# Scratch cells for the wait-carrying Pool instructions in the segment-max phase

A Trainium2 kernel in raw Bass, reviewed for correctness before it was run.

## The reference

~~~python
import numpy as np
import jax
import jax.numpy as jnp
def _softmax(x, axis=-1):
    return jax.nn.softmax(x, axis=axis)
def _gelu(x):
    return jax.nn.gelu(x, approximate=True)
def _silu(x):
    return jax.nn.silu(x)
def _sigmoid(x):
    return jax.nn.sigmoid(x)
def _layernorm(x, axis=-1, eps=1e-05):
    m = jnp.mean(x, axis=axis, keepdims=True)
    v = jnp.var(x, axis=axis, keepdims=True)
    return (x - m) / jnp.sqrt(v + eps)
def _scatter_add(tgt, idx, src, axis=0):
    return tgt.at[idx].add(src)
def _segment_sum(src, seg, n):
    return jax.ops.segment_sum(src, seg, n)
kernel_name = 'mk_gps_d1_gnn_r32_ae7279'
def setup_inputs(seed: int=0):
    np.random.seed(seed)
    _w = jnp.asarray
    def _rec_inputs():
        import jax
        import jax.numpy as jnp
        _gk = jax.random.key(seed)
        x = -8.776e-05 + 1 * jax.random.normal(jax.random.fold_in(_gk, 1), (3125, 256), jnp.float32)
        src = jax.random.randint(jax.random.fold_in(_gk, 2), (50000,), 0, 3125, jnp.int32)
        dst = jnp.minimum((3125 * jax.random.uniform(jax.random.fold_in(_gk, 3), (50000,)) ** 2.0).astype(jnp.int32), 99999)
        _o = jnp.argsort(dst, stable=True)
        src = src[_o]
        dst = dst[_o]
        return (x, src, dst)
    x, src, dst = _rec_inputs()
    def _L0_gnn_setup():
        import jax, jax.numpy as jnp
        import numpy as np
        N = 625
        E = 10000
        D_IN = 256
        HID = 64
        HEADS = 4
        D_OUT = 256
        EPS = 1e-05
        SLOPE = 0.2
        def _gat(x, src, dst, W, a_src, a_dst, b, heads, ch, concat):
            n = x.shape[0]
            h = (x @ W).reshape(n, heads, ch)
            es = (h * a_src).sum(-1)
            ed = (h * a_dst).sum(-1)
            e = jax.nn.leaky_relu(es[src] + ed[dst], SLOPE)
            m = jax.ops.segment_max(e, dst, num_segments=n)
            w = jnp.exp(e - m[dst])
            den = jax.ops.segment_sum(w, dst, num_segments=n)
            alpha = w / den[dst]
            msg = h[src] * alpha[:, :, None]
            out = jax.ops.segment_sum(msg, dst, num_segments=n)
            out = out.reshape(n, heads * ch) if concat else out.mean(axis=1)
            return out + b
        def _layernorm(x, g, b):
            mu = x.mean(-1, keepdims=True)
            v = ((x - mu) ** 2).mean(-1, keepdims=True)
            return (x - mu) * jax.lax.rsqrt(v + EPS) * g + b
        key = jax.random.key(seed)
        ks = jax.random.split(key, 10)
        def glorot(k, shape):
            fan_in, fan_out = (shape[0], int(np.prod(shape[1:])))
            s = np.sqrt(2.0 / (fan_in + fan_out)).astype(np.float32)
            return jax.random.normal(k, shape, dtype=jnp.float32) * s
        x = jax.random.normal(ks[0], (N, D_IN), dtype=jnp.float32)
        edge_index = jax.random.randint(ks[1], (2, E), 0, N, dtype=jnp.int64)
        return {'x': x, 'edge_index': edge_index, 'W1': glorot(ks[2], (D_IN, HEADS * HID)), 'a1_src': glorot(ks[3], (HEADS, HID)), 'a1_dst': glorot(ks[4], (HEADS, HID)), 'b1': jnp.zeros((HEADS * HID,), jnp.float32), 'ln_g': jnp.ones((HEADS * HID,), jnp.float32), 'ln_b': jnp.zeros((HEADS * HID,), jnp.float32), 'W2': glorot(ks[5], (HEADS * HID, D_OUT)), 'a2_src': glorot(ks[6], (1, D_OUT)), 'a2_dst': glorot(ks[7], (1, D_OUT)), 'b2': jnp.zeros((D_OUT,), jnp.float32)}
    _L0_gnn_all = _L0_gnn_setup()
    _L0_gnn_in = {k: v for k, v in _L0_gnn_all.items() if k in ('W1', 'a1_src', 'a1_dst', 'b1', 'ln_g', 'ln_b', 'W2', 'a2_src', 'a2_dst', 'b2')}
    del _L0_gnn_all
    def _L0_mix_setup():
        import jax, jax.numpy as jnp
        import numpy as np
        B, N, C = (8, 256, 256)
        HEADS, DH, KR = (8, 32, 4)
        INNER = HEADS * DH
        FF = 4 * C
        EPS = 1e-05
        def layernorm(x, g, b):
            mu = jnp.mean(x, axis=-1, keepdims=True)
            var = jnp.mean((x - mu) ** 2, axis=-1, keepdims=True)
            return (x - mu) * jax.lax.rsqrt(var + EPS) * g + b
        key = jax.random.key(seed)
        ks = jax.random.split(key, 16)
        s = 0.02
        return {'x': jax.random.normal(ks[0], (B, N, C), jnp.float32), 'ln1_g': jnp.ones((C,), jnp.float32), 'ln1_b': jnp.zeros((C,), jnp.float32), 'Wx': jax.random.normal(ks[1], (C, INNER), jnp.float32) * s, 'bx': jnp.zeros((INNER,), jnp.float32), 'Wq': jax.random.normal(ks[2], (DH, KR), jnp.float32) * s, 'Wk': jax.random.normal(ks[3], (DH, KR), jnp.float32) * s, 'Wv': jax.random.normal(ks[4], (DH, DH), jnp.float32) * s, 'Wo': jax.random.normal(ks[5], (INNER, C), jnp.float32) * s, 'bo': jnp.zeros((C,), jnp.float32), 'ln2_g': jnp.ones((C,), jnp.float32), 'ln2_b': jnp.zeros((C,), jnp.float32), 'W1': jax.random.normal(ks[6], (C, FF), jnp.float32) * s, 'b1': jnp.zeros((FF,), jnp.float32), 'W2': jax.random.normal(ks[7], (FF, C), jnp.float32) * s, 'b2': jnp.zeros((C,), jnp.float32)}
    _L0_mix_all = _L0_mix_setup()
    _L0_mix_in = {k: v for k, v in _L0_mix_all.items() if k in ('ln1_g', 'ln1_b', 'Wx', 'bx', 'Wq', 'Wk', 'Wv', 'Wo', 'bo', 'ln2_g', 'ln2_b', 'W1', 'b1', 'W2', 'b2')}
    del _L0_mix_all
    def _L0_ffn_setup():
        import jax, jax.numpy as jnp
        import numpy as np
        D_MODEL = 256
        EXPERT_DIM = 512
        NUM_EXPERTS = 8
        TOP_K = 2
        SEQ_LEN = 64
        BATCH = 2
        key = jax.random.key(seed)
        ks = jax.random.split(key, 8)
        s = 0.02
        x = jax.random.normal(ks[0], (SEQ_LEN, BATCH, D_MODEL), dtype=jnp.float32)
        Wg = jax.random.normal(ks[1], (D_MODEL, NUM_EXPERTS), dtype=jnp.float32) * s
        bg = jax.random.normal(ks[2], (NUM_EXPERTS,), dtype=jnp.float32) * s
        bias = jnp.zeros((NUM_EXPERTS,), dtype=jnp.float32)
        W1 = jax.random.normal(ks[3], (NUM_EXPERTS, D_MODEL, EXPERT_DIM), dtype=jnp.float32) * s
        b1 = jax.random.normal(ks[4], (NUM_EXPERTS, EXPERT_DIM), dtype=jnp.float32) * s
        W2 = jax.random.normal(ks[5], (NUM_EXPERTS, EXPERT_DIM, D_MODEL), dtype=jnp.float32) * s
        b2 = jax.random.normal(ks[6], (NUM_EXPERTS, D_MODEL), dtype=jnp.float32) * s
        return {'x': x, 'Wg': Wg, 'bg': bg, 'bias': bias, 'W1': W1, 'b1': b1, 'W2': W2, 'b2': b2}
    _L0_ffn_all = _L0_ffn_setup()
    _L0_ffn_in = {k: v for k, v in _L0_ffn_all.items() if k in ('Wg', 'bg', 'bias', 'W1', 'b1', 'W2', 'b2')}
    del _L0_ffn_all
    return {'x': x, 'src': src, 'dst': dst, 'L0_gnn_W1': _L0_gnn_in['W1'], 'L0_gnn_a1_src': _L0_gnn_in['a1_src'], 'L0_gnn_a1_dst': _L0_gnn_in['a1_dst'], 'L0_gnn_b1': _L0_gnn_in['b1'], 'L0_gnn_ln_g': _L0_gnn_in['ln_g'], 'L0_gnn_ln_b': _L0_gnn_in['ln_b'], 'L0_gnn_W2': _L0_gnn_in['W2'], 'L0_gnn_a2_src': _L0_gnn_in['a2_src'], 'L0_gnn_a2_dst': _L0_gnn_in['a2_dst'], 'L0_gnn_b2': _L0_gnn_in['b2'], 'L0_mix_ln1_g': _L0_mix_in['ln1_g'], 'L0_mix_ln1_b': _L0_mix_in['ln1_b'], 'L0_mix_Wx': _L0_mix_in['Wx'], 'L0_mix_bx': _L0_mix_in['bx'], 'L0_mix_Wq': _L0_mix_in['Wq'], 'L0_mix_Wk': _L0_mix_in['Wk'], 'L0_mix_Wv': _L0_mix_in['Wv'], 'L0_mix_Wo': _L0_mix_in['Wo'], 'L0_mix_bo': _L0_mix_in['bo'], 'L0_mix_ln2_g': _L0_mix_in['ln2_g'], 'L0_mix_ln2_b': _L0_mix_in['ln2_b'], 'L0_mix_W1': _L0_mix_in['W1'], 'L0_mix_b1': _L0_mix_in['b1'], 'L0_mix_W2': _L0_mix_in['W2'], 'L0_mix_b2': _L0_mix_in['b2'], 'L0_ffn_Wg': _L0_ffn_in['Wg'], 'L0_ffn_bg': _L0_ffn_in['bg'], 'L0_ffn_bias': _L0_ffn_in['bias'], 'L0_ffn_W1': _L0_ffn_in['W1'], 'L0_ffn_b1': _L0_ffn_in['b1'], 'L0_ffn_W2': _L0_ffn_in['W2'], 'L0_ffn_b2': _L0_ffn_in['b2']}
def reference(x, src, dst, L0_gnn_W1, L0_gnn_a1_src, L0_gnn_a1_dst, L0_gnn_b1, L0_gnn_ln_g, L0_gnn_ln_b, L0_gnn_W2, L0_gnn_a2_src, L0_gnn_a2_dst, L0_gnn_b2, L0_mix_ln1_g, L0_mix_ln1_b, L0_mix_Wx, L0_mix_bx, L0_mix_Wq, L0_mix_Wk, L0_mix_Wv, L0_mix_Wo, L0_mix_bo, L0_mix_ln2_g, L0_mix_ln2_b, L0_mix_W1, L0_mix_b1, L0_mix_W2, L0_mix_b2, L0_ffn_Wg, L0_ffn_bg, L0_ffn_bias, L0_ffn_W1, L0_ffn_b1, L0_ffn_W2, L0_ffn_b2):
    import jax
    import jax.numpy as jnp
    def _L0_gnn_ref(x, edge_index, W1, a1_src, a1_dst, b1, ln_g, ln_b, W2, a2_src, a2_dst, b2):
        import jax, jax.numpy as jnp
        import numpy as np
        N = 625
        E = 10000
        D_IN = 256
        HID = 64
        HEADS = 4
        D_OUT = 256
        EPS = 1e-05
        SLOPE = 0.2
        def _gat(x, src, dst, W, a_src, a_dst, b, heads, ch, concat):
            n = x.shape[0]
            h = (x @ W).reshape(n, heads, ch)
            es = (h * a_src).sum(-1)
            ed = (h * a_dst).sum(-1)
            e = jax.nn.leaky_relu(es[src] + ed[dst], SLOPE)
            m = jax.ops.segment_max(e, dst, num_segments=n)
            w = jnp.exp(e - m[dst])
            den = jax.ops.segment_sum(w, dst, num_segments=n)
            alpha = w / den[dst]
            msg = h[src] * alpha[:, :, None]
            out = jax.ops.segment_sum(msg, dst, num_segments=n)
            out = out.reshape(n, heads * ch) if concat else out.mean(axis=1)
            return out + b
        def _layernorm(x, g, b):
            mu = x.mean(-1, keepdims=True)
            v = ((x - mu) ** 2).mean(-1, keepdims=True)
            return (x - mu) * jax.lax.rsqrt(v + EPS) * g + b
        loops = jnp.arange(N, dtype=edge_index.dtype)
        src = jnp.concatenate([edge_index[0], loops])
        dst = jnp.concatenate([edge_index[1], loops])
        h = _gat(x, src, dst, W1, a1_src, a1_dst, b1, HEADS, HID, True)
        h = jax.nn.relu(_layernorm(h, ln_g, ln_b))
        out = _gat(h, src, dst, W2, a2_src, a2_dst, b2, 1, D_OUT, False)
        return out
    def _L0_mix_ref(x, ln1_g, ln1_b, Wx, bx, Wq, Wk, Wv, Wo, bo, ln2_g, ln2_b, W1, b1, W2, b2):
        import jax, jax.numpy as jnp
        import numpy as np
        B, N, C = (8, 256, 256)
        HEADS, DH, KR = (8, 32, 4)
        INNER = HEADS * DH
        FF = 4 * C
        EPS = 1e-05
        def layernorm(x, g, b):
            mu = jnp.mean(x, axis=-1, keepdims=True)
            var = jnp.mean((x - mu) ** 2, axis=-1, keepdims=True)
            return (x - mu) * jax.lax.rsqrt(var + EPS) * g + b
        b, n, c = x.shape
        h = layernorm(x, ln1_g, ln1_b)
        xm = h @ Wx + bx
        xm = xm.reshape(b, n, HEADS, DH).transpose(0, 2, 1, 3)
        q = jax.nn.softmax(xm @ Wq, axis=-1)
        k = jax.nn.softmax(xm @ Wk, axis=-2)
        v = xm @ Wv
        kv = jnp.einsum('bhnr,bhnd->bhrd', k, v)
        qkv = jnp.einsum('bhnr,bhrd->bhnd', q, kv)
        attn = qkv.transpose(0, 2, 1, 3).reshape(b, n, INNER) @ Wo + bo
        fx = attn + x
        h2 = layernorm(fx, ln2_g, ln2_b)
        m = jax.nn.gelu(h2 @ W1 + b1, approximate=False) @ W2 + b2
        return m + fx
    def _L0_ffn_ref(x, Wg, bg, bias, W1, b1, W2, b2):
        import jax, jax.numpy as jnp
        import numpy as np
        D_MODEL = 256
        EXPERT_DIM = 512
        NUM_EXPERTS = 8
        TOP_K = 2
        SEQ_LEN = 64
        BATCH = 2
        x_flat = x.reshape(-1, D_MODEL)
        gate_logits = x_flat @ Wg + bg + bias
        topk_vals, topk_idx = jax.lax.top_k(gate_logits, TOP_K)
        topk_w = jax.nn.softmax(topk_vals, axis=-1)
        combine = (jax.nn.one_hot(topk_idx, NUM_EXPERTS, dtype=x.dtype) * topk_w[..., None]).sum(axis=1)
        h = jax.nn.relu(jnp.einsum('td,edh->teh', x_flat, W1) + b1)
        y = jnp.einsum('teh,ehd->ted', h, W2) + b2
        out = jnp.einsum('ted,te->td', y, combine)
        return out.reshape(x.shape)
    edge_index = jnp.stack([src, dst])
    xn = _layernorm(x, axis=-1)
    x = x + _L0_gnn_ref(xn, edge_index, L0_gnn_W1, L0_gnn_a1_src, L0_gnn_a1_dst, L0_gnn_b1, L0_gnn_ln_g, L0_gnn_ln_b, L0_gnn_W2, L0_gnn_a2_src, L0_gnn_a2_dst, L0_gnn_b2) + _L0_mix_ref(xn[None], L0_mix_ln1_g, L0_mix_ln1_b, L0_mix_Wx, L0_mix_bx, L0_mix_Wq, L0_mix_Wk, L0_mix_Wv, L0_mix_Wo, L0_mix_bo, L0_mix_ln2_g, L0_mix_ln2_b, L0_mix_W1, L0_mix_b1, L0_mix_W2, L0_mix_b2)[0]
    x = x + _L0_ffn_ref(_layernorm(x, axis=-1)[None], L0_ffn_Wg, L0_ffn_bg, L0_ffn_bias, L0_ffn_W1, L0_ffn_b1, L0_ffn_W2, L0_ffn_b2)[0]
    return x
_drawn_inputs = setup_inputs
def setup_inputs(seed=0):
    import zlib
    import numpy as np
    out = dict(_drawn_inputs(seed))
    spreads = {'L0_gnn_b1': (0.0, 0.394),
     'L0_gnn_ln_g': (1.0, 0.6),
     'L0_gnn_ln_b': (0.0, 0.8),
     'L0_gnn_b2': (0.0, 0.551),
     'L0_mix_ln1_g': (1.0, 0.6),
     'L0_mix_ln1_b': (0.0, 0.8),
     'L0_mix_bx': (0.0, 0.8),
     'L0_mix_bo': (0.0, 0.611),
     'L0_mix_ln2_g': (1.0, 0.6),
     'L0_mix_ln2_b': (0.0, 2.0),
     'L0_mix_b1': (0.0, 1.444),
     'L0_mix_b2': (0.0, 0.589),
     'L0_ffn_bias': (0.0, 1.553)}
    factors = {'L0_gnn_a2_dst': 22.804,
     'L0_mix_Wx': 8.0,
     'L0_mix_Wq': 8.0,
     'L0_mix_Wk': 8.0,
     'L0_mix_Wv': 8.0,
     'L0_mix_Wo': 8.0,
     'L0_ffn_bg': 64.0,
     'L0_ffn_b1': 64.0,
     'L0_ffn_b2': 28.733,
     'L0_gnn_a1_dst': 6.838,
     'L0_gnn_a2_src': 4.574,
     'L0_ffn_Wg': 7.771,
     'L0_ffn_W1': 6.476,
     'L0_ffn_W2': 5.126}
    for name, (base, spread) in spreads.items():
        noise = np.random.default_rng([zlib.crc32(name.encode()), seed]).standard_normal(out[name].shape)
        drawn = base * np.exp(spread * noise) if base else spread * noise
        out[name] = jnp.asarray(drawn.astype(out[name].dtype))
    for name, factor in factors.items():
        out[name] = (out[name] * factor).astype(out[name].dtype)
    return out
~~~

## The kernel before

This version failed with a data race:

~~~text
RaceCondition: Single-core race (core 0)
WRITE(pool_scratch_m_7) without proper synchronization with prior op WRITE(pool_scratch_m_7) which is Pool instruction #705, but this WRITE is only synchronized with Pool instructions through #704.
Prior Instruction I-1826 :  PL TensorTensor wait:S[fetched_1]>=1 out=[dt.float32@pool_scratch_m_7_set:[[2, 1], [1, 1]]] in=[dt.float32@ones_0_set:[[128, 1], [1, 1]], dt.float32@ones_0_set:[[128, 1], [1, 1]]] op=AluOpType.add 
Current Instruction I-1843 :  PL TensorTensor wait:S[fetched_1]>=R[Pool_tmp_1840] out=[dt.float32@pool_scratch_m_7_set:[[2, 1], [1, 1]]] in=[dt.float32@ones_0_set:[[128, 1], [1, 1]], dt.float32@ones_0_set:[[128, 1], [1, 1]]] op=AluOpType.add 
~~~

Parts that the change does not touch are left out, as marked.

~~~python
from contextlib import ExitStack, contextmanager
import concourse.bass as bass
from concourse import mybir
F32 = mybir.dt.float32
I32 = mybir.dt.int32
U32 = mybir.dt.uint32
ALU = mybir.AluOpType
ACT = mybir.ActivationFunctionType
AX = mybir.AxisListType
P = 128
N, C, E = 3125, 256, 50000
NT = -(-N // P)
NP = NT * P
LAST = N - (NT - 1) * P
LOOPS = 625
CC = C // P
HEADS1, HID = 4, C // 4
MH, DH, KR = 8, 32, 4
FF = 4 * C
FM = FF // P
EX, ED = 8, 512
FE = ED // P
EPS = 1e-5
SLOPE = 0.2
HALF = 4
EC = -(-E // (P * 2 * HALF)) * 2 * HALF
BATCH = 4
TILES = -(-(E // P + NT) // (2 * BATCH)) * 2 * BATCH
NB = TILES // BATCH
DEPTH = 4
assert NB % DEPTH == 0
TT = TILES + BATCH
TR = TT // 4
SLOTS = TT * P
PAD_DST = NP + P - 1
FAR = float(1 << 22)
# ... lines 37 to 63 left out
def build(nc, a, out):
    with ExitStack() as top:
        phases = iter(range(99))
        def alloc(stack):
            n = next(phases)
            return lambda name, shape, dt=F32: stack.enter_context(nc.sbuf_tensor(f"{name}_{n}", shape, dt))
        def sems(stack):
            taken = []
            def sem(name):
                taken.append(nc.alloc_semaphore(name=name))
# ... lines 74 to 79 left out
        sorted_edges = nc.dram_tensor("sorted_edges", [SLOTS, 2], I32).ap()
        dst_row = nc.dram_tensor("dst_row", [SLOTS], F32).ap()
        src_row = nc.dram_tensor("src_row", [SLOTS], F32).ap()
        table1 = nc.dram_tensor("table1", [NP, C + HEADS1], F32).ap()
        table2 = nc.dram_tensor("table2", [NP, C + 1], F32).ap()
        mixed = nc.dram_tensor("mixed", [NP, C], F32).ap()
# ... lines 86 to 117 left out
def node_phase(nc, a, k, alloc, sems, sorted_edges, table1, mixed):
    with ExitStack() as st:
# ... lines 120 to 125 left out
        SORTED = 5
# ... lines 127 to 135 left out
        cur_pair = sb("cur_pair", [P, 2, HALF, 2], I32)
        scratch = sb("pool_scratch", [1, 1])
        xn = sb("xn", [P, NT, C])
        halves, gap, mv = sb("halves", [P, NT, 6]), sb("gap", [P, NT]), sb("mv", [P, NT, 2])
# ... lines 140 to 154 left out
        QK = MH * KR
# ... lines 156 to 168 left out
        def pt(name, shape):
            return st.enter_context(nc.psum_tensor(name, shape, F32))
# ... lines 171 to 173 left out
        FB = 512 // P
# ... lines 175 to 194 left out
        with nc.Block() as block:
# ... lines 196 to 245 left out
            def _(pool):
# ... lines 247 to 254 left out
                for out_, pattern, step in ((k["iota_row"], [[1, P]], 0), (k["iota_col"], [[1, 1]], 1), (bnum, [[1, NT + 3]], 0)):
                    own.did(pool.iota(out_[:], pattern, base=0, channel_multiplier=step,
                                      allow_small_or_imprecise_dtypes=True))
                own.did(pool.memset(scratch[:], 0.0))
                own.did(pool.affine_select(out=k["loops"][:], in_=ones[:, 0:NT], compare_op=ALU.is_ge, fill=0.0,
                                           base=LOOPS - 1, pattern=[[-P, NT]], channel_multiplier=-1))
# ... lines 261 to 269 left out
                def half(i, y, again):
# ... lines 271 to 276 left out
                    pool.wait_ge(pool_copied, (i * 2 + y + 1) * 2)
                    pool.tensor_tensor(scratch[:], ones[0:1, 0:1], ones[0:1, 0:1], ALU.add).then_inc(consts, 1)
                    for j in range(HALF):
                        pool.indirect_dma_start(sorted_edges, bass.IndirectOffsetOnAxis(cur_slot[:, y, j:j + 1], 0),
# ... lines 281 to 541 left out
                    pe.wait_ge(xcur_set, t + 1)
                    for c in range(CC):
                        pe.transpose(ps_a[:, c * P:(c + 1) * P], xcur[:, c * P:(c + 1) * P], ident[:])
                    for c in range(CC):
                        last = pe.transpose(ps_b[:, c * P:(c + 1) * P], hn[:, c * P:(c + 1) * P], ident[:])
                    last.then_inc(turned, 1)
                def h_and_xm(t):
                    pe.wait_ge(xnT_set, t + 1)
                    pe.wait_ge(h_out, 3 * t + 3)
                    for c in range(CC):
                        last = pe.matmul(ps_c[:, 0:C + 2 * HEADS1], xnT[:, c, :], gat_w[:, c, :], start=c == 0, stop=c == CC - 1)
                    last.then_inc(h_done, 1)
                    pe.wait_ge(hnT_set, 2 * t + 2)
                    for m in range(CC):
                        for c in range(CC):
                            last = pe.matmul(ps_d[:, m * P:(m + 1) * P], wx[:, c, m * P:(m + 1) * P], hnT[:, c, :],
                                             start=c == 0, stop=c == CC - 1)
                    last.then_inc(xm_done, 1)
                def qkv(t):
                    pe.wait_ge(xmT_set, 2 * t + 2)
                    pe.wait_ge(v_out, t + 1)
                    pe.wait_ge(qk_out, 2 * t + 2)
                    for c in range(CC):
                        pe.matmul(ps_e[:, 0:C], xmT[:, c, :], wv[:, c, :], start=c == 0, stop=c == CC - 1)
                    for c in range(CC):
                        pe.matmul(ps_f[:, P:P + QK], xmT[:, c, :], wq[:, c, :], start=c == 0, stop=c == CC - 1)
                    for c in range(CC):
                        last = pe.matmul(ps_f[0:QK, 0:P], wk[:, c, :], xmT[:, c, :], start=c == 0, stop=c == CC - 1)
                    last.then_inc(qkv_done, 1)
                turn(0)
                with pe.Fori(0, NT - 1) as t:
                    h_and_xm(t)
                    turn(t + 1)
                    qkv(t)
                h_and_xm(NT - 1)
                qkv(NT - 1)
                pe.sem_inc(qk_turned, 1)
                pe.wait_ge(h_out, 3 * NT + 3)
                pe.matmul(ps_c[0:QK, 0:C + 1], zrow[:, 0:QK], zrow[:], start=True, stop=False,
                          skip_group_check=True).then_inc(kv_done, 1)
                with pe.Fori(0, NT) as t:
                    pe.wait_ge(cur_set, 2 * t + 2)
                    pe.transpose(ps_a[0:QK, 0:P], qcur[:], ident[:])
                    pe.transpose(ps_b[:, 0:QK], kcur[:], ident[0:QK, 0:QK]).then_inc(qk_turned, 1)
                    pe.wait_ge(qT_set, 2 * t + 2)
                    pe.matmul(ps_c[0:QK, 0:C + 1], ek[:], tile_of(v1, t), start=False, stop=False,
                              skip_group_check=True).then_inc(kv_done, 1)
                pe.matmul(ps_c[0:QK, 0:C + 1], zrow[:, 0:QK], zrow[:], start=False, stop=True,
                          skip_group_check=True).then_inc(kv_done, 1)
                pe.wait_ge(kv_set, 1)
                for c in range(CC):
                    last = pe.transpose(ps_a[:, c * QK:(c + 1) * QK], kv[:, c * P:(c + 1) * P], ident[0:QK, 0:QK])
                last.then_inc(kv_turned, 1)
                pe.wait_ge(kvT_set, 1)
                for c in range(CC):
                    last = pe.matmul(ps_b[0:QK, 0:C], kvT[:, c, :], wo[:, c, :], start=c == 0, stop=c == CC - 1)
                last.then_inc(ko_done, 1)
                pe.wait_ge(ko_set, 1)
                pe.sem_inc(fx_set, 1)
                pe.sem_inc(attn_done, 1)
                with pe.Fori(0, NT) as t:
                    pe.wait_ge(qTcur_set, t + 1)
                    pe.wait_ge(fx_set, t + 1)
                    pe.matmul(ps_d[:, 0:C], qTcur[:], ko[:], start=True, stop=True).then_inc(attn_done, 1)
                pe.wait_ge(fx_set, NT + 1)
                def turn_fn(t):
                    pe.wait_ge(fn_set, t + 1)
                    pe.wait_ge(fnT_set, 2 * t + 2)
                    for c in range(CC):
                        last = pe.transpose(ps_a[:, c * P:(c + 1) * P], hn[:, c * P:(c + 1) * P], ident[:])
                    last.then_inc(fn_turned, 1)
                def up(t, y):
                    pe.wait_ge(fnT_set, 2 * t + 4)
                    pe.wait_ge(g_set, FM * (t + 1))
                    for f in range(FM):
                        for c in range(CC):
                            last = pe.matmul(ps_ff[y][f // FB][:, f % FB * P:(f % FB + 1) * P],
                                             w1[:, c, f * P:(f + 1) * P], hnT[:, c, :], start=c == 0, stop=c == CC - 1)
                    last.then_inc(ff_done, 1)
                def down(t, y):
                    pe.wait_ge(g_set, FM * (t + 3))
                    pe.wait_ge(mix_set, t + 1)
                    pe.matmul(ps_d[:, 0:C], ones[0:1, :], b2_row[:], start=True, stop=False)
                    for f in range(FM):
                        last = pe.matmul(ps_d[:, 0:C], gT[:, y, f, :], w2[:, f, :], start=False, stop=f == FM - 1)
                    last.then_inc(m_done, 1)
                pe.sem_inc(fn_turned, 1)
                pe.sem_inc(fnT_set, 2)
                pe.sem_inc(g_set, 2 * FM)
                pe.sem_inc(mix_set, 1)
                pe.sem_inc(m_done, 2)
                turn_fn(0)
                up(0, 0)
                turn_fn(1)
                with pe.Fori(0, (NT - 3) // 2) as i:
                    for y in range(2):
                        up(i * 2 + y + 1, 1 - y)
                        turn_fn(i * 2 + y + 2)
                        down(i * 2 + y, y)
                up(NT - 2, 1)
                turn_fn(NT - 1)
                down(NT - 3, 0)
                up(NT - 1, 0)
                down(NT - 2, 1)
                down(NT - 1, 0)
def edge_tables(nc, k, alloc, sems, sorted_edges, dst_row, src_row):
    with ExitStack() as st:
        sb, sem = alloc(st), sems(st)
        rows = sb("rows", [TR, 4, P, 2], I32)
        part = sb("part", [TR, 4, P], I32)
        names = ("src_f", "dst_lo", "src_hi", "block", "src_lo", "pad")
        src_f, dst_lo, src_hi, block_f, src_lo, pad = (sb(n, [TR, 4, P]) for n in names)
        ps = [st.enter_context(nc.psum_tensor(f"ps_t{j}", [P, 512], F32)) for j in range(4)]
        rows_in, own_s, rows_set, turned = sem("rows_in"), sem("tables_own"), sem("rows_set"), sem("tables_turned")
        rows_out = sem("rows_out")
        with nc.Block() as block:
            @block.sync
            def _(sp):
                sp.dma_start(rows[:].rearrange("t c p w -> t c (p w)"),
                             sorted_edges.rearrange("(c t p) w -> t c (p w)", c=4, p=P)).then_inc(rows_in, 16)
                sp.wait_ge(rows_set, 1)
                sp.dma_start(dst_row.rearrange("(c t p) -> t c p", c=4, p=P), dst_lo[:]).then_inc(rows_out, 16)
                sp.dma_start(src_row.rearrange("(c t p) -> t c p", c=4, p=P), src_lo[:]).then_inc(rows_out, 16)
                sp.wait_ge(rows_out, 32)
            @block.vector
            def _(dve):
                own = Steps(dve, own_s)
                link = own.link
                dve.wait_ge(rows_in, 16)
                src, dst = rows[:, :, :, 0], rows[:, :, :, 1]
                own.did(dve.tensor_copy(src_f[:], src))
                link(dve.tensor_copy(pad[:], dst))
                own.did(dve.tensor_scalar(pad[:], pad[:], float(NP), float(P), ALU.is_ge, ALU.mult))
                link(dve.tensor_scalar(part[:], dst, P - 1, None, ALU.bitwise_and))
                link(dve.tensor_copy(dst_lo[:], part[:]))
                link(dve.tensor_tensor(dst_lo[:], dst_lo[:], pad[:], ALU.add))
                link(dve.tensor_scalar(part[:], src, P - 1, None, ALU.bitwise_and))
                link(dve.tensor_copy(src_lo[:], part[:]))
                link(dve.tensor_scalar(part[:], src, 7, None, ALU.arith_shift_right))
                link(dve.tensor_copy(src_hi[:], part[:]))
                link(dve.tensor_scalar(part[:], dst, 7, None, ALU.arith_shift_right))
                link(dve.tensor_copy(block_f[:], part[:]))
                dve.tensor_scalar(block_f[:], block_f[:], float(NT - 1), None, ALU.min).then_inc(rows_set, 1)
                dve.wait_ge(turned, 4)
                for j, dst_t in enumerate((k["src_col"][:], k["dst_col"][:], k["hi_col"][:])):
                    dve.tensor_copy(dst_t, ps[j][:, 0:TT])
                own.did(dve.memset(k["block_row"][:, 0:BATCH], 0))
                own.did(dve.tensor_copy(k["block_row"][:, BATCH:], ps[3][0:1, 0:TT]))
                own.settle()
            @block.tensor
            def _(pe):
                pe.wait_ge(rows_set, 1)
                for j, t in enumerate((src_f, dst_lo, src_hi, block_f)):
                    for c in range(4):
                        last = pe.transpose(ps[j][:, c * TR:(c + 1) * TR], t[:, c, :], k["ident"][0:TR, 0:TR])
                    last.then_inc(turned, 1)
def segment_max(nc, layer, H, k, es, ed, top_e, em, alloc, sems, src_row):
    with ExitStack() as st:
        sb, sem = alloc(st), sems(st)
        def s(name):
            return sem(f"{name}_{layer}")
        low, low_row, floor_ = sb("low", [P, 1]), sb("low_row", [1, 1]), sb("floor", [P, 1])
        raised = sb("raised", [P, NT, H])
        zeros = sb("zeros", [1, H * P])
        src_b = sb("src_b", [P, 2, BATCH * P])
        pick_lo = sb("pick_lo", [P, 2, BATCH * P])
        pick_hi = sb("pick_hi", [P, 2, BATCH, NT])
        picked = sb("picked", [P, BATCH, NT, H])
        es_e = sb("es_e", [P, 2, BATCH, H])
        spread = sb("spread", [P, 2, BATCH, H, P])
        best = sb("best", [P, BATCH, H])
        is_dst = sb("is_dst", [P, 2, BATCH, P])
        iota_row, iota_col = k["iota_row"], k["iota_col"]
        ps_f = [st.enter_context(nc.psum_tensor(f"ps_f{y}_{layer}", [P, 512], F32)) for y in range(2)]
        ps_v = st.enter_context(nc.psum_tensor(f"ps_v_{layer}", [P, BATCH, 512], F32))
        own_s, low_set, low_turned, low_spread = s("max_own"), s("low_set"), s("low_turned"), s("low_spread")
        src_in = [s(f"src_in{y}") for y in range(2)]
        picks_set, fetched, fetch_read = s("picks_set"), s("fetched"), s("fetch_read")
        es_set, dst_set, spread_set, turned, best_set = s("es_set"), s("dst_set"), s("spread_set"), s("spread_turned"), s("best_set")
        hi_set, dst_copied = s("hi_set"), s("dst_copied")
        dst_cur, scratch = sb("dst_cur", [P, 2, BATCH]), sb("pool_scratch_m", [1, 2])
        src_rows = src_row.rearrange("(b n) -> b n", n=BATCH * P)
        with nc.Block() as block:
            @block.sync
            def _(sp):
                def fetch(i, y):
                    b = i * 2 + y
                    sp.wait_ge(picks_set, b + 1)
                    sp.dma_start(src_b[:, y, :], src_rows[bass.ds(b, 1), :].to_broadcast([P, BATCH * P])).then_inc(src_in[y], 16)
                with sp.Fori(0, NB // 2) as i:
                    fetch(i, 0)
                    fetch(i, 1)
                fetch(NB // 2, 0)
            @block.vector
            def _(dve):
                own = Steps(dve, own_s)
                link = own.link
                own.did(dve.memset(zeros[:], 0.0))
                link(dve.tensor_reduce(low[:], es[:].rearrange("p t h -> p (t h)"), AX.X, ALU.min))
                dve.sem_inc(low_set, 1)
                dve.wait_ge(low_turned, 1)
                dve.tensor_reduce(low_row[:], ps_f[0][0:1, 0:P], AX.X, ALU.min).then_inc(low_set, 1)
                dve.wait_ge(low_spread, 1)
                link(dve.tensor_scalar(floor_[:], ps_f[1][:, 0:1], -1.0, None, ALU.add))
                link(dve.tensor_scalar(raised[:], es[:], floor_[:, 0:1], None, ALU.subtract))
                link(dve.tensor_tensor(top_e[:], raised[:], k["loops"][:].unsqueeze(2).to_broadcast([P, NT, H]), ALU.mult))
                dve.sem_inc(fetch_read, 2)
                dve.sem_inc(best_set, BATCH)
                def tile_onehot(b, y):
                    dve.tensor_tensor(pick_hi[:, y], iota_row[:, 0:NT].unsqueeze(1).to_broadcast([P, BATCH, NT]),
                                      k["hi_col"][:, bass.ds(b * BATCH, BATCH)].unsqueeze(2).to_broadcast([P, BATCH, NT]),
                                      ALU.is_equal).then_inc(hi_set, 1)
                def fold(b):
                    blocks = blocks_of(nc, mybir.EngineType.DVE, k, b)
                    for j in range(BATCH + 1):
                        if j < BATCH:
                            dve.wait_ge(turned, BATCH * (b + 2) + j + 1)
                            dve.tensor_reduce(best[:, j, :], ps_v[:, j, 0:H * P].rearrange("p (h e) -> p h e", h=H), AX.X,
                                              ALU.max).then_inc(best_set, 1)
                        if j > 0:
                            at = top_e[:, bass.ds(blocks[j - 1], 1), :].rearrange("p o h -> p (o h)")
                            dve.wait_ge(best_set, BATCH * (b + 2) + j)
                            own.settle()
                            own.did(dve.tensor_tensor(at, at, best[:, j - 1, :], ALU.max))
                def step(i, y):
                    b = i * 2 + y
                    tile_onehot(b + 1, 1 - y)
                    dve.wait_ge(fetched, b + 3)
                    dve.wait_ge(hi_set, b + 1)
                    dve.tensor_tensor(picked[:], ps_f[y][:, 0:BATCH * NT * H].rearrange("p (k t h) -> p k t h", k=BATCH, h=H),
                                      pick_hi[:, y].unsqueeze(3).to_broadcast([P, BATCH, NT, H]), ALU.mult).then_inc(fetch_read, 1)
                    dve.wait_ge(fetch_read, b + 3)
                    dve.tensor_reduce(es_e[:, y], picked[:].rearrange("p k t h -> p k h t"), AX.X, ALU.add).then_inc(es_set, 1)
                    fold(b - 1)
                tile_onehot(0, 0)
                with own.loop(NB // 2, 2 * BATCH) as i:
                    step(i, 0)
                    step(i, 1)
                fold(NB - 1)
                own.settle()
                m = em[:, :, H:2 * H]
                link(dve.tensor_copy(em[:, :, 0:H], ed[:]))
                link(dve.scalar_tensor_tensor(top_e[:], top_e[:], floor_[:, 0:1], ed[:], ALU.add, ALU.add))
                link(dve.scalar_tensor_tensor(m, top_e[:], SLOPE, top_e[:], ALU.mult, ALU.max))
            @block.gpsimd
            def _(pool):
                pool.sem_inc(picks_set, 2)
                def carry(cell):
                    pool.tensor_tensor(scratch[:, cell:cell + 1], k["ones"][0:1, 0:1], k["ones"][0:1, 0:1], ALU.add)
                def picks(i, y):
                    b = i * 2 + y
                    pool.wait_ge(src_in[y], (i + 1) * 16)
                    pool.wait_ge(fetched, b + 1)
                    carry(0)
                    pool.tensor_scalar(pick_lo[:, y, :], src_b[:, y, :], iota_col[:, 0:1], None, ALU.is_equal).then_inc(picks_set, 1)
                def to_dst(i, y):
                    b = i * 2 + y
                    pool.wait_ge(turned, BATCH * (b + 1))
                    pool.tensor_copy(dst_cur[:, y, :], k["dst_col"][:, bass.ds(b * BATCH, BATCH)]).then_inc(dst_copied, 1)
                    pool.wait_ge(dst_copied, b + 1)
                    carry(1)
                    for j in range(BATCH):
                        pool.tensor_scalar(is_dst[:, y, j, :], iota_row[:], dst_cur[:, y, j:j + 1],
                                           None, ALU.is_equal).then_inc(dst_set, 1)
                picks(0, 0)
                with pool.Fori(0, NB // 2) as i:
                    picks(i, 1)
                    to_dst(i, 0)
                    picks(i + 1, 0)
                    to_dst(i, 1)
            @block.scalar
            def _(act):
                with act.Fori(0, NB // 2) as i:
                    for y in range(2):
                        b = i * 2 + y
                        act.wait_ge(turned, BATCH * (b + 1))
                        act.wait_ge(es_set, b + 1)
                        for j in range(BATCH):
                            act.wait_ge(dst_set, BATCH * b + j + 1)
                            for h in range(H):
                                act.activation(spread[:, y, j, h, :], is_dst[:, y, j, :], ACT.Copy,
                                               scale=es_e[:, y, j, h:h + 1]).then_inc(spread_set, 1)
            @block.tensor
            def _(pe):
                pe.sem_inc(turned, BATCH)
                pe.wait_ge(low_set, 1)
                for j in range(BATCH):
                    pe.matmul(ps_v[:, j, 0:H * P], zeros[:, 0:P], zeros[:, 0:H * P], start=True, stop=True).then_inc(turned, 1)
                pe.transpose(ps_f[0][0:1, 0:P], low[:], k["ident"][:]).then_inc(low_turned, 1)
                pe.wait_ge(low_set, 2)
                pe.matmul(ps_f[1][:, 0:1], k["ones"][0:1, :], low_row[:], start=True, stop=True).then_inc(low_spread, 1)
                pe.sem_inc(fetched, 2)
                def fetch(i, y):
                    b = i * 2 + y
                    pe.wait_ge(picks_set, b + 3)
                    pe.wait_ge(fetch_read, b + 1)
                    for j in range(BATCH):
                        last = pe.matmul(ps_f[y][:, j * NT * H:(j + 1) * NT * H], pick_lo[:, y, j * P:(j + 1) * P],
                                         raised[:].rearrange("p t h -> p (t h)"), start=True, stop=True)
                    last.then_inc(fetched, 1)
                def step(i, y):
                    b = i * 2 + y
                    fetch(*((i, 1) if y == 0 else (i + 1, 0)))
                    pe.wait_ge(spread_set, BATCH * H * (b + 1))
                    for j in range(BATCH):
                        pe.wait_ge(best_set, BATCH * (b + 1) + j + 1)
                        for h in range(H):
                            last = pe.transpose(ps_v[:, j, h * P:(h + 1) * P], spread[:, y, j, h, :], k["ident"][:])
                        last.then_inc(turned, 1)
                fetch(0, 0)
                with pe.Fori(0, NB // 2) as i:
                    step(i, 0)
                    step(i, 1)
def weighted_sum(nc, layer, H, k, em, es, acc, wself, table, alloc, sems, dst_row):
    with ExitStack() as st:
        sb, sem = alloc(st), sems(st)
        def s(name):
            return sem(f"{name}_{layer}")
        W = C + H
        BY_ACT = 2 if H > 1 else BATCH
        zeros = sb("zeros", [1, W])
        dst_b = sb("dst_b", [P, 2, BATCH * P])
        to_edge = sb("to_edge", [P, 2, BATCH * P])
        to_dst = sb("to_dst", [P, DEPTH, BATCH, P])
        rows = sb("rows_h", [P, DEPTH, BATCH, W])
        logit, leaky = sb("logit", [P, 2, BATCH, H]), sb("leaky", [P, 2, BATCH, H])
        cur = sb("cur_src", [P, DEPTH, BATCH], I32)
        scratch = sb("pool_scratch_h", [1, 1])
        tself = sb("tself", [P, NT, H])
        ps_e = [st.enter_context(nc.psum_tensor(f"ps_e{y}_{layer}", [P, 512], F32)) for y in range(2)]
        ps_o = st.enter_context(nc.psum_tensor(f"ps_o_{layer}", [P, BATCH, 512], F32))
        own_s, self_set, self_exp = s("sum_own"), s("self_set"), s("self_exp")
        dst_in = [s(f"dst_in{y}") for y in range(2)]
        gathered = [[s(f"gathered{y}{j}") for j in range(BATCH)] for y in range(DEPTH)]
        copied, onehots, fetched, ed_read = s("copied"), s("onehots"), s("ed_fetched"), s("ed_read")
        zeros_set, act_msg, to_dst_set = s("zeros_set"), s("act_msg"), s("to_dst_set")
        logit_set, w_set, msg_set, summed, added = s("logit_set"), s("w_set"), s("msg_set"), s("summed"), s("added")
        dst_rows = dst_row.rearrange("(b n) -> b n", n=BATCH * P)
        with nc.Block() as block:
            @block.sync
            def _(sp):
                def fetch(i, y):
                    b = i * 2 + y
                    sp.wait_ge(onehots, b + 1)
                    sp.dma_start(dst_b[:, y, :], dst_rows[bass.ds(b, 1), :].to_broadcast([P, BATCH * P])).then_inc(dst_in[y], 16)
                with sp.Fori(0, NB // 2) as i:
                    fetch(i, 0)
                    fetch(i, 1)
                fetch(NB // 2, 0)
            @block.gpsimd
            def _(pool):
                pool.memset(scratch[:], 0.0)
                def gather(i, y):
                    b = i * DEPTH + y
                    pool.wait_ge(summed, BATCH * (b + 1))
                    pool.tensor_copy(cur[:, y, :], k["src_col"][:, bass.ds(b * BATCH, BATCH)]).then_inc(copied, 1)
                    pool.wait_ge(copied, b + 1)
                    pool.tensor_tensor(scratch[:], k["ones"][0:1, 0:1], k["ones"][0:1, 0:1], ALU.add)
                    for j in range(BATCH):
                        pool.indirect_dma_start(rows[:, y, j, :], None, table,
                                                bass.IndirectOffsetOnAxis(cur[:, y, j:j + 1], 0)).then_inc(gathered[y][j], 16)
                with pool.Fori(0, NB // DEPTH) as i:
                    for y in range(DEPTH):
                        gather(i, y)
            @block.vector
            def _(dve):
                own = Steps(dve, own_s)
                link = own.link
                m = em[:, :, H:2 * H]
                dve.memset(zeros[:], 0.0).then_inc(zeros_set, 1)
                own.did(dve.memset(acc[:], 0.0))
                link(dve.tensor_tensor(tself[:], es[:], em[:, :, 0:H], ALU.add))
                link(dve.scalar_tensor_tensor(tself[:], tself[:], SLOPE, tself[:], ALU.mult, ALU.max))
                link(dve.tensor_tensor(tself[:], tself[:], m, ALU.subtract))
                dve.tensor_scalar(tself[:], tself[:], 1.0, None, ALU.min).then_inc(self_set, 1)
                dve.sem_inc(onehots, 2)
                dve.sem_inc(ed_read, 2)
                dve.sem_inc(added, BATCH)
                def onehot(i, y4, j):
                    b = i * DEPTH + y4
                    if j == 0:
                        dve.wait_ge(summed, BATCH * (b + 1))
                    dve.tensor_scalar(to_dst[:, y4, j, :], k["iota_row"][:], k["dst_col"][:, bass.ds(b * BATCH + j, 1)],
                                      None, ALU.is_equal).then_inc(to_dst_set, 1)
                    if j == BATCH - 1:
                        y = y4 % 2
                        dve.wait_ge(dst_in[y], (i * (DEPTH // 2) + y4 // 2 + 1) * 16)
                        dve.wait_ge(fetched, b + 1)
                        dve.tensor_scalar(to_edge[:, y, :], dst_b[:, y, :], k["iota_col"][:, 0:1], None, ALU.is_equal).then_inc(onehots, 1)
                def add(b, between):
                    blocks = blocks_of(nc, mybir.EngineType.DVE, k, b)
                    for j in range(BATCH):
                        at = acc[:, bass.ds(blocks[j], 1), :].rearrange("p o c -> p (o c)")
                        dve.wait_ge(summed, BATCH * (b + DEPTH) + j + 1)
                        dve.wait_ge(added, BATCH * (b + 2) + j)
                        dve.tensor_tensor(at, at, ps_o[:, j, 0:W], ALU.add).then_inc(added, 1)
                        between(j)
                def step(i, y4):
                    b, y = i * DEPTH + y4, y4 % 2
                    after = (i, y4 + 1) if y4 + 1 < DEPTH else (i + 1, 0)
                    for j in range(BATCH):
                        dve.wait_ge(gathered[y4][j], (i + 1) * 16)
                    dve.wait_ge(fetched, b + 3)
                    edm = ps_e[y][:, 0:BATCH * 2 * H].rearrange("p (k w) -> p k w", w=2 * H)
                    own.did(dve.tensor_tensor(logit[:, y], rows[:, y4, :, C:W], edm[:, :, 0:H], ALU.add))
                    onehot(*after, 0)
                    own.settle()
                    own.did(dve.scalar_tensor_tensor(leaky[:, y], logit[:, y], SLOPE, logit[:, y], ALU.mult, ALU.max))
                    onehot(*after, 1)
                    own.settle()
                    dve.tensor_tensor(logit[:, y], leaky[:, y], edm[:, :, H:2 * H], ALU.subtract).then_inc(ed_read, 1)
                    onehot(*after, 2)
                    dve.wait_ge(ed_read, b + 3)
                    dve.tensor_scalar(leaky[:, y], logit[:, y], 1.0, None, ALU.min).then_inc(logit_set, 1)
                    onehot(*after, 3)
                    def message(j):
                        j += BY_ACT
                        if j < BATCH:
                            dve.wait_ge(w_set, b + 1)
                            msg = rows[:, y4, j, 0:C].rearrange("p (h d) -> p h d", h=H)
                            dve.tensor_tensor(msg, msg, rows[:, y4, j, C:W].unsqueeze(2).to_broadcast([P, H, C // H]),
                                              ALU.mult).then_inc(msg_set, 1)
                    add(b - 1, message)
                for j in range(BATCH):
                    onehot(0, 0, j)
                with own.loop(NB // DEPTH, DEPTH * 2) as i:
                    for y in range(DEPTH):
                        step(i, y)
                add(NB - 1, lambda j: None)
                dve.wait_ge(added, BATCH * (NB + 2))
                dve.wait_ge(self_exp, 1)
                link(dve.tensor_tensor(wself[:], wself[:], k["loops"][:].unsqueeze(2).to_broadcast([P, NT, H]), ALU.mult))
            @block.scalar
            def _(act):
                act.wait_ge(self_set, 1)
                act.activation(wself[:], tself[:], ACT.Exp).then_inc(self_exp, 1)
                with act.Fori(0, NB // DEPTH) as i:
                    for y in range(DEPTH):
                        b = i * DEPTH + y
                        act.wait_ge(logit_set, b + 1)
                        act.activation(rows[:, y, :, C:W], leaky[:, y % 2], ACT.Exp).then_inc(w_set, 1)
# ... lines 983 to 1042 left out
def between_layers(nc, a, k, acc, wself, alloc, sems, table2):
    with ExitStack() as st:
# ... lines 1045 to 1053 left out
        ps_t = st.enter_context(nc.psum_tensor("ps_t", [P, 512], F32))
        ps_h = st.enter_context(nc.psum_tensor("ps_h", [P, 512], F32))
# ... lines 1056 to 1116 left out
def experts(nc, a, k, acc, wself, alloc, sems, mixed, out):
    with ExitStack() as st:
# ... lines 1119 to 1124 left out
        GROUP = 5
# ... lines 1126 to 1138 left out
        ps_t = st.enter_context(nc.psum_tensor("ps_xt", [P, 512], F32))
        ps_c = st.enter_context(nc.psum_tensor("ps_cb", [P, 512], F32))
        ps_h = [st.enter_context(nc.psum_tensor(f"ps_eh{y}", [P, 512], F32)) for y in range(2)]
        ps_turn, ps_lg = (ps_t, ps_h[0]), (ps_c, ps_h[1])
        ps_y = [st.enter_context(nc.psum_tensor(f"ps_ey{y}", [P, 512], F32)) for y in range(2)]
# ... lines 1144 to 1146 left out
        S = {n: sem("ffn_" + n) for n in names}
# ... lines 1148 to 1343 left out
_INS = ["x", "src", "dst"] + ["L0_gnn_" + n for n in ("W1", "a1_src", "a1_dst", "b1", "ln_g", "ln_b", "W2", "a2_src", "a2_dst", "b2")] \
    + ["L0_mix_" + n for n in ("ln1_g", "ln1_b", "Wx", "bx", "Wq", "Wk", "Wv", "Wo", "bo", "ln2_g", "ln2_b", "W1", "b1", "W2", "b2")] \
    + ["L0_ffn_" + n for n in ("Wg", "bg", "bias", "W1", "b1", "W2", "b2")]
def kernel(**inputs):
# ... lines 1348 to 1353 left out
    for name in _INS:
        array = _np.ascontiguousarray(inputs[name])
        arrays[f"in_{name}"] = array
        args[name] = nc.dram_tensor(f"in_{name}", array.shape, _mybir.dt.from_np(array.dtype), kind="ExternalInput").ap()
    out = nc.dram_tensor("out", [N, C], F32, kind="ExternalOutput").ap()
# ... lines 1359 to 1362 left out
~~~

## The change

In `segment_max`, the Pool engine builds the source one-hots (`picks`) and destination one-hots (`to_dst`), and puts a tiny dummy add in front of each to take the semaphore wait. The previous version was stopped because the dummy adds of two successive `picks` calls wrote the same cell with nothing ordering them. This version widens `pool_scratch_m` to three cells: one per parity of `picks` and one for `to_dst`. Each cell is then rewritten only after a wait that already covers its previous write.

~~~diff
--- before.py
+++ after.py
@@ -718,9 +718,9 @@
         src_in = [s(f"src_in{y}") for y in range(2)]
         picks_set, fetched, fetch_read = s("picks_set"), s("fetched"), s("fetch_read")
         es_set, dst_set, spread_set, turned, best_set = s("es_set"), s("dst_set"), s("spread_set"), s("spread_turned"), s("best_set")
         hi_set, dst_copied = s("hi_set"), s("dst_copied")
-        dst_cur, scratch = sb("dst_cur", [P, 2, BATCH]), sb("pool_scratch_m", [1, 2])
+        dst_cur, scratch = sb("dst_cur", [P, 2, BATCH]), sb("pool_scratch_m", [1, 3])
         src_rows = src_row.rearrange("(b n) -> b n", n=BATCH * P)
         with nc.Block() as block:
             @block.sync
             def _(sp):
@@ -791,16 +791,16 @@
                 def picks(i, y):
                     b = i * 2 + y
                     pool.wait_ge(src_in[y], (i + 1) * 16)
                     pool.wait_ge(fetched, b + 1)
-                    carry(0)
+                    carry(y)
                     pool.tensor_scalar(pick_lo[:, y, :], src_b[:, y, :], iota_col[:, 0:1], None, ALU.is_equal).then_inc(picks_set, 1)
                 def to_dst(i, y):
                     b = i * 2 + y
                     pool.wait_ge(turned, BATCH * (b + 1))
                     pool.tensor_copy(dst_cur[:, y, :], k["dst_col"][:, bass.ds(b * BATCH, BATCH)]).then_inc(dst_copied, 1)
                     pool.wait_ge(dst_copied, b + 1)
-                    carry(1)
+                    carry(2)
                     for j in range(BATCH):
                         pool.tensor_scalar(is_dst[:, y, j, :], iota_row[:], dst_cur[:, y, j:j + 1],
                                            None, ALU.is_equal).then_inc(dst_set, 1)
                 picks(0, 0)
~~~

## The check

The check is the build for the chip, then a run in the instruction-level simulator with its race detector on. The run must end, and the outputs must be finite and agree with the reference within bounds. The ways it can end:

A. it passes
B. a data race: two accesses to the same memory (SBUF, PSUM or DRAM) that nothing orders, a PSUM bank conflict among them
C. a semaphore race: a wait that different increments can meet, or an increment or clear that is not ordered with a wait and can change what the wait sees
D. deadlock or hang: instructions wait on each other for ever, whether the build finds the cycle, the simulator stops, or the run times out
E. NaN or inf turns up in an output or on the way
F. wrong values: finite, but they differ from the reference by more than the check allows
G. a read of memory that was never written or still holds another tile's data, or an access out of bounds
H. the build refuses the kernel: no space, an operand or instruction that the hardware rules do not allow, or a check of the builder such as low-precision accumulation
I. the chip stops the program with an error

## The review, before the run

**Scratch cells (the changed part).** Only Pool writes them and nothing reads them, so only write-after-write matters. The printed race report shows that Pool's program order does not order two such writes for the detector, so each pair needs a wait or an explicit drain. Pool order is `picks(0,0)`, then per trip `picks(i,1)`, `to_dst(i,0)`, `picks(i+1,0)`, `to_dst(i,1)`.

- The reported pair was `picks(0,0)` and `picks(0,1)`. The second waits for `fetched >= 2`, which `pe.sem_inc(fetched, 2)` alone meets, so it learns nothing of Pool's first add. They now write cells 0 and 1.
- Cell 0: `picks` at b=2i+2 waits for `fetched >= 2i+3`, so fetch 2i is done. That fetch waited for `picks_set >= 2i+3`, the increment of the `tensor_scalar` just after the earlier carry. The `dst_copied` wait in `to_dst(i,0)` covers it as well.
- Cell 1: b=2i+3 waits for `fetched >= 2i+4`, hence fetch 2i+1, hence picks 2i+1. It is ordered the same way.
- Cell 2: `carry(2)` follows `pool.wait_ge(dst_copied, b + 1)`. That increment comes from a copy issued after the previous `carry(2)`. The node phase uses the same pattern and ran before the reported stop.
- Cells 0 and 1 are adjacent 4-byte words written without mutual order. This needs a detector that compares exact ranges. `edge_tables` already writes neighbouring parts of `block_row` with no settle between them.

**Rest of `segment_max`, which the earlier run had not completed.**

- `pick_lo[y]`: the `fetched >= b+1` wait means fetch b-2 has finished reading.
- `src_b[y]`: SP waits for `picks_set >= b+1`, so picks b-2 is done. `src_in` is per parity with one DMA in flight. The tail `fetch(NB // 2, 0)` matches the last `picks(i + 1, 0)`, and `src_rows` has NB+1 = 105 rows.
- `dst_cur[y]`, `is_dst[y]`, `spread[y]`: `turned` starts at 4, gains 4 from the zero matmuls, and is 4(b+3) after step b. Waiting for 4(b+1) means step b-2 has ended, and with it the ACT and Pool reads.
- `pick_hi`: the reader b-1 is covered by `dve.wait_ge(fetch_read, b + 3)` inside the previous step.
- `picked` and `es_e`: the later `best_set` waits in `fold` cover the previous DVE reduce. `fold(b-2)` also waits on `turned`, which covers ACT's reads of `es_e`.
- `best` and `top_e`: `own.settle()` precedes each read-modify-write. `best[3]` of the previous fold is settled at j=1 of the next. There are eight `did` calls per trip against `2 * BATCH`.
- PSUM: `ps_f` needs 400 columns in layer 1 and `ps_v` exactly 512, within one bank per matmul. `fetch_read` and `best_set` keep PE off a bank DVE is reading.

**Deadlock.** Pool reaches `picks(b+1)` after `to_dst(b-1)`, which needs PE step b-3 only. PE step b needs picks b+1 and `to_dst(b)`. DVE step b needs fetch b, which PE issues before step b. There is no cycle, and the first trip starts on the initial increments.

**`weighted_sum` (visible part).** Its single scratch cell is rewritten only after `copied >= b+1`, from a copy behind the previous add, and the first memset is covered too. `leaky[y]` reuse is ordered by `w_set` in layer 1. In layer 2 it relies on the summed chain through ACT's messages; PE's side is not shown. The `added` counts close at BATCH·(NB+2).

**Shapes and numerics.** The scratch grows by 4 bytes and no value depends on it. `dst_col` and `src_row` have a padding batch for b=NB.

**Least trust:** code behind the old stopping point that is not shown, chiefly PE and ACT of `weighted_sum` and the expert phase. A further race there would now be reached. The visible code offers none.

Chances: A 0.70, B 0.12, C 0.03, D 0.04, E 0.01, F 0.05, G 0.02, H 0.02, I 0.01.

Forecast: A

## The result

The version passed the check.

## Why

**The stopped version.** The message names the pair. The earlier add has `wait:S[fetched_1]>=1`, a fixed number, which is `picks(0, 0)` before the loop. The later add takes its wait value from a register, so it is inside `pool.Fori`.

The first add there is `picks(i, 1)` at i=0, with b=1 and `pool.wait_ge(fetched, b + 1)` asking for 2. `pe.sem_inc(fetched, 2)` meets that alone, so the wait says nothing about Pool's own first add. Its `src_in` wait does not help either. SP's fetch of b=1 waits for `picks_set` at 2, which `pool.sem_inc(picks_set, 2)` supplies.

Only this pair of old cell-0 writes was open. Every later pair of `picks` calls has a `to_dst` between them. There `pool.wait_ge(dst_copied, b + 1)` waits for a copy issued after the earlier add.

**Cell 0 now.** It is first rewritten at b=2, which waits for `fetched >= 3`. Two of those counts are the initial ones, so PE's fetch 0 must be complete. Fetch 0 has passed `pe.wait_ge(picks_set, b + 3)`, the initial two plus the `pick_lo` write of picks 0. That write comes after picks 0's `carry`. The same count holds at every even b.

**Cell 1.** Its first rewrite is at b=3. `fetched >= 4` means fetch 1, hence `picks_set >= 4`, hence picks 1. The same holds at every odd b.

**Cell 2.** `carry(2)` stands right after the `dst_copied` wait. The copy that meets it was issued after the previous `carry(2)`.

**Why three cells.** Suppose `to_dst` had kept `carry(1)` while `picks` moved to `carry(y)`. Then `to_dst(i, 1)` would write cell 1, and `picks(i + 1, 1)` would be the next call to write it. The latest Pool instructions which that call's waits lead back to are those of picks 2i+1, which Pool issued before that `to_dst`. By this count the pair has no order (not run).

**Neighbouring cells.** The adds of `picks(0, 0)` and `picks(0, 1)` are still unordered with each other. They write separate words, and the passing run shows that the detector accepts this.

**What lay behind the old stop.** The first run ended before it could test the rest. By count, `turned` reaches 4(b+3) after step b. A wait for 4(b+1) therefore releases `dst_cur`, `is_dst` and `spread` of two batches earlier. `ps_f` holds 400 of 512 columns in layer 1. `src_rows` has 105 rows for the tail fetch at b=104. The pass agrees with these counts.

**Not settled.** The pass does not show the margin of the numerical comparison. It also does not say which line orders the accesses in the parts left out, such as PE and ACT in `weighted_sum`.

## On a chip

No chip run is shown. By the Trainium skill's GPSIMD page each Q7 core serves its own 16 partitions of every instruction and starts the next instruction when its share is done, so the one-partition scratch cells belong to a single core; that they are therefore safe on a chip is an inference. The skill's VectorE page reports a trn2 bug in which high-rate semaphore increments from one engine can deadlock another, and this kernel increments densely from several engines, so that remains open.

## The review in hindsight

The deciding step was to pin the reported pair to `picks(0,0)` and `picks(0,1)` and to see that `pe.sem_inc(fetched, 2)` alone meets the second wait. It then traced cells 0 and 1 back through `fetched` and `picks_set` to the earlier add, with counts, and cell 2 through `dst_copied`.

It also asked whether unordered writes to adjacent 4-byte words would be flagged, and answered from `block_row` in `edge_tables`. That was a fair precedent, and the run confirmed it.

Two things were left unsaid. The first pair of cell-0 writes was the only open one on that cell in the old code, because every later pair has a `dst_copied` wait between. And had `to_dst` kept `carry(1)`, sharing cell 1 would have opened a new pair. Neither affects the forecast.

The 0.12 kept for a further race was reasonable, since the first run had stopped early in `segment_max` and parts of the later phases are left out above.

## What to carry to other kernels

When a dummy Pool instruction carries a wait, its own output is a write that needs ordering against the next dummy write to the same cell. Check whether the carried wait is met by an initial `sem_inc` alone: if so, and if that `sem_inc` does not itself come after a wait on the engine's earlier work, it proves nothing about that work on the first trips. When a race is cured by splitting a scratch buffer, follow each cell from one write to the next, the prologue and first trip included, and give a cell to each call site whose waits do not cover the others' writes. Here the race report ended the run; code behind such a stop must be counted afresh.
